# Reordering the start of the kernel: input and constant loads, first LayerNorm tiles, first gate/up units and the first down-weight loads

A Trainium2 kernel in raw Bass for eight cores, reviewed for correctness before it was run.

## The reference

~~~python
import numpy as np
import jax
import jax.numpy as jnp
def _softmax(x, axis=-1):
    return jax.nn.softmax(x, axis=axis)
def _gelu(x):
    return jax.nn.gelu(x, approximate=True)
def _silu(x):
    return jax.nn.silu(x)
def _sigmoid(x):
    return jax.nn.sigmoid(x)
def _layernorm(x, axis=-1, eps=1e-5):
    m = jnp.mean(x, axis=axis, keepdims=True)
    v = jnp.var(x, axis=axis, keepdims=True)
    return (x - m) / jnp.sqrt(v + eps)
def _scatter_add(tgt, idx, src, axis=0):
    return tgt.at[idx].add(src)
def _segment_sum(src, seg, n):
    return jax.ops.segment_sum(src, seg, n)
kernel_name = 'mk_recurrent_d2_jaxref_1024_f71ae9'
def setup_inputs(seed: int = 0):
    np.random.seed(seed)
    _w = jnp.asarray
    def _L0_attn_setup():
        import jax, jax.numpy as jnp
        import numpy as np
        def _parallel_scan_affine(log_a, b):
            T = log_a.shape[1]
            la, bv = (log_a, b)
            stride = 1
            while stride < T:
                la_prev = jnp.roll(la, stride, axis=1).at[:, :stride, :].set(0.0)
                bv_prev = jnp.roll(bv, stride, axis=1).at[:, :stride, :].set(0.0)
                bv = jnp.exp(la) * bv_prev + bv
                la = la + la_prev
                stride *= 2
            return bv
        key = jax.random.key(seed)
        kx, kwz, kwh = jax.random.split(key, 3)
        B, T, D = (4, 4096, 1024)
        x = jax.random.normal(kx, (B, T, D), dtype=jnp.float32)
        Wz = jax.random.normal(kwz, (D, D), dtype=jnp.float32) * 0.02
        bz = jnp.zeros((D,), dtype=jnp.float32)
        Wh = jax.random.normal(kwh, (D, D), dtype=jnp.float32) * 0.02
        bh = jnp.zeros((D,), dtype=jnp.float32)
        return {'x': x, 'Wz': Wz, 'bz': bz, 'Wh': Wh, 'bh': bh}
    _L0_attn_in = _L0_attn_setup()
    def _L0_ffn_setup():
        import jax, jax.numpy as jnp
        import numpy as np
        DIM = 1024
        HIDDEN = 3072
        SCALE = 1.0 / 127.0
        def _dequant(w_int, dtype):
            return w_int.astype(dtype) * jnp.asarray(SCALE, dtype)
        key = jax.random.key(seed)
        k_x, k_g, k_u, k_d = jax.random.split(key, 4)
        x = jax.random.normal(k_x, (4, 2048, DIM), dtype=jnp.float32)
        w_gate = jax.random.randint(k_g, (HIDDEN, DIM), -127, 128, dtype=jnp.int32)
        w_up = jax.random.randint(k_u, (HIDDEN, DIM), -127, 128, dtype=jnp.int32)
        w_down = jax.random.randint(k_d, (DIM, HIDDEN), -127, 128, dtype=jnp.int32)
        return {'x': x, 'w_gate': w_gate, 'w_up': w_up, 'w_down': w_down}
    _L0_ffn_in = _L0_ffn_setup()
    def _L1_attn_setup():
        import jax, jax.numpy as jnp
        import numpy as np
        DIM = 1024
        key = jax.random.key(seed)
        kx, kw = jax.random.split(key)
        x = jax.random.normal(kx, (4, 2048, DIM), dtype=jnp.float32)
        W_qkv = jax.random.normal(kw, (3 * DIM, DIM), dtype=jnp.float32) * DIM ** (-0.5)
        return {'x': x, 'W_qkv': W_qkv}
    _L1_attn_in = _L1_attn_setup()
    def _L1_ffn_setup():
        import jax, jax.numpy as jnp
        import numpy as np
        DIM = 1024
        def _reference_tuple_inner(x, W_r, W_k, W_v, mu_r, mu_k):
            B, T, C = x.shape
            x_prev = jnp.concatenate([jnp.zeros((B, 1, C), x.dtype), x[:, :-1, :]], axis=1)
            xr = mu_r * x + (1.0 - mu_r) * x_prev
            xk = mu_k * x + (1.0 - mu_k) * x_prev
            r = jax.nn.sigmoid(jnp.einsum('btc,dc->btd', xr, W_r))
            k = jnp.einsum('btc,dc->btd', xk, W_k)
            k_act = jnp.square(jax.nn.relu(k))
            out = r * jnp.einsum('btc,dc->btd', k_act, W_v)
            new_state = x[:, -1, :]
            return (out, new_state)
        key = jax.random.key(seed)
        ks = jax.random.split(key, 6)
        B, T, C = (8, 2048, DIM)
        x = jax.random.normal(ks[0], (B, T, C), dtype=jnp.float32)
        s = 1.0 / np.sqrt(C)
        W_r = jax.random.uniform(ks[1], (C, C), jnp.float32, -s, s)
        W_k = jax.random.uniform(ks[2], (C, C), jnp.float32, -s, s)
        W_v = jax.random.uniform(ks[3], (C, C), jnp.float32, -s, s)
        mu_r = jax.random.uniform(ks[4], (C,), jnp.float32)
        mu_k = jax.random.uniform(ks[5], (C,), jnp.float32)
        return {'x': x, 'W_r': W_r, 'W_k': W_k, 'W_v': W_v, 'mu_r': mu_r, 'mu_k': mu_k}
    _L1_ffn_in = _L1_ffn_setup()
    _d = {
        "L0_attn_x": _L0_attn_in["x"],
        "L0_attn_Wz": _L0_attn_in["Wz"],
        "L0_attn_bz": _L0_attn_in["bz"],
        "L0_attn_Wh": _L0_attn_in["Wh"],
        "L0_attn_bh": _L0_attn_in["bh"],
        "L0_ffn_w_gate": _L0_ffn_in["w_gate"],
        "L0_ffn_w_up": _L0_ffn_in["w_up"],
        "L0_ffn_w_down": _L0_ffn_in["w_down"],
        "L1_attn_W_qkv": _L1_attn_in["W_qkv"],
        "L1_ffn_W_r": _L1_ffn_in["W_r"],
        "L1_ffn_W_k": _L1_ffn_in["W_k"],
        "L1_ffn_W_v": _L1_ffn_in["W_v"],
        "L1_ffn_mu_r": _L1_ffn_in["mu_r"],
        "L1_ffn_mu_k": _L1_ffn_in["mu_k"],
    }
    _x0 = _d["L0_attn_x"]
    _d["L0_attn_x"] = jax.random.normal(jax.random.fold_in(jax.random.key(seed), 1), (8, 2048, 1024), dtype=_x0.dtype)
    del _x0
    return _d
def reference(L0_attn_x, L0_attn_Wz, L0_attn_bz, L0_attn_Wh, L0_attn_bh, L0_ffn_w_gate, L0_ffn_w_up, L0_ffn_w_down, L1_attn_W_qkv, L1_ffn_W_r, L1_ffn_W_k, L1_ffn_W_v, L1_ffn_mu_r, L1_ffn_mu_k):
    def _L0_attn_ref(x, Wz, bz, Wh, bh):
        import jax, jax.numpy as jnp
        import numpy as np
        def _parallel_scan_affine(log_a, b):
            T = log_a.shape[1]
            la, bv = (log_a, b)
            stride = 1
            while stride < T:
                la_prev = jnp.roll(la, stride, axis=1).at[:, :stride, :].set(0.0)
                bv_prev = jnp.roll(bv, stride, axis=1).at[:, :stride, :].set(0.0)
                bv = jnp.exp(la) * bv_prev + bv
                la = la + la_prev
                stride *= 2
            return bv
        z = jax.nn.sigmoid(jnp.einsum('btd,ed->bte', x, Wz) + bz)
        h_tilde = jnp.einsum('btd,ed->bte', x, Wh) + bh
        log_a = jnp.log(1.0 - z + 1e-08)
        b = z * h_tilde
        h_out = _parallel_scan_affine(log_a, b)
        return h_out
    def _L0_ffn_ref(x, w_gate, w_up, w_down):
        import jax, jax.numpy as jnp
        import numpy as np
        DIM = 1024
        HIDDEN = 3072
        SCALE = 1.0 / 127.0
        def _dequant(w_int, dtype):
            return w_int.astype(dtype) * jnp.asarray(SCALE, dtype)
        wg = _dequant(w_gate, x.dtype)
        wu = _dequant(w_up, x.dtype)
        wd = _dequant(w_down, x.dtype)
        gate = jnp.einsum('bsd,hd->bsh', x, wg)
        up = jnp.einsum('bsd,hd->bsh', x, wu)
        h = jax.nn.silu(gate) * up
        return jnp.einsum('bsh,dh->bsd', h, wd)
    def _L1_attn_ref(x, W_qkv):
        import jax, jax.numpy as jnp
        import numpy as np
        DIM = 1024
        qkv = jnp.einsum('bnd,ed->bne', x, W_qkv)
        B, N, _ = qkv.shape
        qkv = qkv.reshape(B, N, 3, DIM).transpose(2, 0, 1, 3)
        q, k, v = (qkv[0], qkv[1], qkv[2])
        scale = DIM ** (-0.5)
        attn = jnp.einsum('bnd,bmd->bnm', q * scale, k)
        attn = jax.nn.softmax(attn, axis=-1)
        out = jnp.einsum('bnm,bmd->bnd', attn, v)
        return out
    def _L1_ffn_ref(x, W_r, W_k, W_v, mu_r, mu_k):
        import jax, jax.numpy as jnp
        import numpy as np
        DIM = 1024
        def _reference_tuple_inner(x, W_r, W_k, W_v, mu_r, mu_k):
            B, T, C = x.shape
            x_prev = jnp.concatenate([jnp.zeros((B, 1, C), x.dtype), x[:, :-1, :]], axis=1)
            xr = mu_r * x + (1.0 - mu_r) * x_prev
            xk = mu_k * x + (1.0 - mu_k) * x_prev
            r = jax.nn.sigmoid(jnp.einsum('btc,dc->btd', xr, W_r))
            k = jnp.einsum('btc,dc->btd', xk, W_k)
            k_act = jnp.square(jax.nn.relu(k))
            out = r * jnp.einsum('btc,dc->btd', k_act, W_v)
            new_state = x[:, -1, :]
            return (out, new_state)
        return _reference_tuple_inner(x, W_r, W_k, W_v, mu_r, mu_k)[0]
    x = L0_attn_x
    xn = _layernorm(x, axis=-1)
    s = _L0_attn_ref(xn, L0_attn_Wz, L0_attn_bz, L0_attn_Wh, L0_attn_bh)
    g = _silu(_L0_ffn_ref(xn, L0_ffn_w_gate, L0_ffn_w_up, L0_ffn_w_down))
    x = x + s * g
    xn = _layernorm(x, axis=-1)
    s = _L1_attn_ref(xn, L1_attn_W_qkv)
    g = _silu(_L1_ffn_ref(xn, L1_ffn_W_r, L1_ffn_W_k, L1_ffn_W_v, L1_ffn_mu_r, L1_ffn_mu_k))
    x = x + s * g
    return x
~~~

## The kernel before

This version passed the check below.

~~~python
import collections
import contextlib
import numpy as np
import ml_dtypes
import concourse.bass as bass
import concourse.mybir as mybir
from concourse.bass_utils import run_bass_kernel_spmd
F32 = mybir.dt.float32
BF16 = mybir.dt.bfloat16
I32 = mybir.dt.int32
AF = mybir.ActivationFunctionType
ALU = mybir.AluOpType
AX = mybir.AxisListType
D, T, H = 1024, 2048, 3072
HT = 1024
SP = 512
NC8, NM, NT = 8, 24, 16
QSCALE = float(D) ** -0.5
FSCALE = 1.0 / (127.0 * 127.0)
EPS_LN = 1e-5
EPS_A = 1e-8
XN = 0
HB = XN + 16384
X1 = HB + 24576
XRK = X1 + 16384
TMP = XRK + 16384
WR = TMP + 8192
ZZ = WR + 8192
ST = ZZ + 10240
MD = ST + 2048
COLS = MD + 1024
KACT, WQ, WK = HB, HB + 8192, HB + 16384
PT0, PB = HB, HB + 16384
XRH, XKH = (XRK, X1), (XRK + 8192, X1 + 8192)
WD = ZZ
HS = ZZ + 6144
GG = HS + 2048
AQK = ZZ
class Sem:
    def __init__(self, h, name):
        self.h, self.name, self.n = h, name, 0
class Line:
    def __init__(self, eng, sem=None, own=False):
        self.eng, self.sem, self.own, self.seen = eng, sem, own, {}
    def after(self, *toks):
        if self.own:
            toks += ((self.sem, self.sem.n),)
        for t in toks:
            if t is not None and t[1] > self.seen.get(t[0].name, 0):
                self.eng.wait_ge(t[0].h, t[1])
                self.seen[t[0].name] = t[1]
    def did(self, ins):
        ins.then_inc(self.sem.h, 1)
        self.sem.n += 1
        return (self.sem, self.sem.n)
def build_program():
    nc = bass.Bass("TRN2", target_bir_lowering=False)
    te, ve, se = nc.tensor, nc.vector, nc.scalar
    def din(name, shape, dt):
        return nc.dram_tensor(name, shape, dt, kind="ExternalInput").ap()
    xt = din("xt", [D, T], F32)
    xk = din("xtok", [T, D], F32)
    wz = din("wz", [NC8, 128, D], F32)
    wh = din("wh", [NC8, 128, D], F32)
    cb = din("cb", [128, 32], F32)
    wg = din("wg", [NM, 128, D], I32)
    wu = din("wu", [NM, 128, D], I32)
    wd = din("wd", [NC8, 128, H], I32)
    wqn = din("wqn", [NC8, 128, D], F32)
    wkn = din("wkn", [NC8, 128, D], F32)
    wvt = din("wvt", [NC8, 128, D], F32)
    wr = din("wr", [NC8, 128, D], F32)
    wk = din("wk", [NC8, 128, D], F32)
    wv = din("wv", [NC8, 128, D], F32)
    onesd = din("onesd", [128, 128], BF16)
    identd = din("identd", [128, 128], BF16)
    out = nc.dram_tensor("out", [D, T], F32, kind="ExternalOutput").ap()
    x1s = nc.dram_tensor("x1s", [NC8, 128, T], F32, kind="Internal").ap()
    gs = nc.dram_tensor("gs", [NC8, 128, T], BF16, kind="Internal").ap()
    es = contextlib.ExitStack()
    S = es.enter_context(nc.sbuf_tensor("S", [128, COLS], BF16))
    ones = es.enter_context(nc.sbuf_tensor("ones", [128, 128], BF16))
    ident = es.enter_context(nc.sbuf_tensor("ident", [128, 128], BF16))
    CB = es.enter_context(nc.sbuf_tensor("CB", [128, 64], F32))
    BN = es.enter_context(nc.sbuf_tensor("BN", [128, 16 * 12], F32))
    MV = es.enter_context(nc.sbuf_tensor("MV", [128, 64], F32))
    DG = es.enter_context(nc.sbuf_tensor("DG", [128, 256], BF16))
    PS = es.enter_context(nc.psum_tensor("PS", [128, 4096], F32))
    def bf(col, n):
        return S[:, col:col + n]
    def fp(col, n):
        return S[:, col:col + 2 * n].bitcast(F32)
    def sem(name):
        return Sem(es.enter_context(nc.semaphore(name)), name)
    def sems(name, n):
        return [sem(f"{name}{i}") for i in range(n)]
    PE, DVE, ACT = Line(te, sem("s_pe")), Line(ve, sem("s_dve"), True), Line(se, sem("s_act"), True)
    POOL, SYN = Line(nc.gpsimd), Line(nc.sync)
    def dma(line, dst, src, s):
        line.eng.dma_start(dst, src).then_inc(s.h, 16)
        s.n += 16
        return (s, s.n)
    bank_free = [None] * 8
    ring = collections.deque(range(8))
    def bank():
        b = ring[0]
        ring.rotate(-1)
        PE.after(bank_free[b])
        return b
    def ps(b, n=512):
        return PS[:, b * 512:b * 512 + n]
    def psb(b):
        return PS[:, b * 512:(b + 1) * 512].bitcast(BF16)
    def mms(dst, pairs):
        n = len(pairs)
        for i, (l, r) in enumerate(pairs):
            ins = te.matmul(dst, l, r, start=(i == 0), stop=(i == n - 1))
        return PE.did(ins)
    def mul(o, a, b):
        return DVE.did(ve.tensor_mul(o, a, b))
    def chunks(ap, c):
        return ap.rearrange("p (c j) -> p c j", c=c)
    wseq = []
    w_sem = sems("s_w", 8)
    w_free = [None] * 8
    w_tok = []
    def w_load():
        k = len(w_tok)
        if k < len(wseq):
            POOL.after(w_free[k % 8])
            w_tok.append(dma(POOL, bf(WR + (k % 8) * 1024, 1024), wseq[k], w_sem[k % 8]))
    def w_done(k, tok):
        w_free[k % 8] = tok
        w_load()
    def w_tile(k, c):
        return S[:, WR + (k % 8) * 1024 + c * 128:WR + (k % 8) * 1024 + (c + 1) * 128]
    for h in range(2):
        for m in range(NM):
            wseq += [wg[m], wu[m]]
        for e in range(NC8):
            wseq += [wz[e], wh[e]]
    for h in range(2):
        wseq += [wk[o] for o in range(NC8)]
        for o in range(NC8):
            wseq += [wv[o], wr[o]]
    wpos = 0
    d_sem = sems("s_d", 2)
    d_free = [None, None]
    d_tok = []
    def d_load():
        k = len(d_tok)
        if k < 16:
            POOL.after(d_free[k % 2])
            d_tok.append(dma(POOL, bf(WD + (k % 2) * 3072, 3072), wd[k % 8], d_sem[k % 2]))
    with es:
        c_sem = sem("s_c")
        for dst, src in ((CB[:, 0:32], cb), (ones[:], onesd), (ident[:], identd)):
            c_tok = dma(SYN, dst, src, c_sem)
        NBZ, BH, MUR, MUK, EPS = 32, 8, 16, 24, 40
        xk_sem = sems("s_xk", 8)
        def x_tile(i):
            return fp(X1 + (i % 8) * 2048, 1024)
        xk_tok = [dma(SYN, x_tile(i), xk[i * 128:(i + 1) * 128, :], xk_sem[i]) for i in range(8)]
        for _ in range(8):
            w_load()
        d_load()
        d_load()
        eps_tok = DVE.did(ve.memset(CB[:, EPS:EPS + 1], EPS_LN))
        DVE.after(c_tok)
        nbz_tok = DVE.did(ve.tensor_scalar(CB[:, NBZ:NBZ + 8], CB[:, 0:8], -1.0, None, ALU.mult))
        ACT.after(eps_tok, nbz_tok)
        PE.after(c_tok)
        ln0_tok = {}
        xn_tok = {}
        xnb_free = [None] * 4
        xfree = {}
        def ln0_stats(i):
            DVE.after(xk_tok[i])
            x = x_tile(i)
            b = BN[:, i * 12:i * 12 + 12]
            DVE.did(ve.bn_stats(b[:, 0:6], x[:, 0:512]))
            t = DVE.did(ve.bn_stats(b[:, 6:12], x[:, 512:1024]))
            DVE.after(t)
            ln0_tok[i] = DVE.did(ve.bn_aggr(MV[:, i * 2:i * 2 + 2], b))
        def ln0_rstd(i, n=1):
            var = MV[:, i * 2:(i + n) * 2].rearrange("p (t k) -> p t k", k=2)[:, :, 1:2]
            rs = MV[:, 32 + i:32 + i + n].rearrange("p (t k) -> p t k", k=1)
            ACT.after(ln0_tok[i + n - 1])
            t = ACT.did(se.activation(rs, var, AF.Ln, bias=CB[:, EPS:EPS + 1]))
            ACT.after(t)
            t = ACT.did(se.activation(rs, rs, AF.Exp, scale=-0.5))
            for q in range(i, i + n):
                ln0_tok[q] = t
        def ln0_norm(i):
            xb = bf(XRK + (i % 4) * 1024, 1024)
            DVE.after(ln0_tok[i], xnb_free[i % 4])
            t = DVE.did(ve.tensor_scalar(xb, x_tile(i), MV[:, i * 2:i * 2 + 1], MV[:, 32 + i:33 + i],
                                         ALU.subtract, ALU.mult))
            ln0_tok[i] = t
            xfree[i] = t
            if i + 8 < NT:
                SYN.after(t)
                xk_tok.append(dma(SYN, x_tile(i + 8), xk[(i + 8) * 128:(i + 9) * 128, :], xk_sem[i]))
        def ln0_transpose(i):
            xb = bf(XRK + (i % 4) * 1024, 1024)
            PE.after(ln0_tok[i])
            b = bank()
            for c in range(NC8):
                ins = te.transpose(psb(b)[:, c * 128:(c + 1) * 128], xb[:, c * 128:(c + 1) * 128], ident[:])
            t = PE.did(ins)
            xnb_free[i % 4] = t
            h, off = i // 8, (i % 8) * 128
            dst = chunks(bf(XN + h * 8192, 8192), 8)[:, :, off:off + 128]
            ACT.after(t)
            t = ACT.did(se.activation(dst, chunks(psb(b), 8), AF.Identity))
            bank_free[b] = t
            xn_tok[i] = t
        for i in range(8):
            ln0_stats(i)
            ln0_rstd(i)
            ln0_norm(i)
            if i < 4:
                ln0_transpose(i)
        late0 = collections.deque()
        for i in range(8, NT, 4):
            late0.append(lambda i=i: [ln0_stats(q) for q in range(i, i + 4)])
            late0.append(lambda i=i: (ln0_rstd(i, 4), [ln0_norm(q) for q in range(i, i + 4)]))
            late0.append(lambda: None)
            late0.append(lambda i=i: [ln0_transpose(q) for q in range(i, i + 2)])
            late0.append(lambda i=i: [ln0_transpose(q) for q in range(i + 2, i + 4)])
        hs_free = collections.deque([None] * 4)
        hs_slot = collections.deque(range(4))
        h_tok = {}
        def xn_span(h, c, s):
            return S[:, XN + h * 8192 + c * 1024 + s * 512:XN + h * 8192 + c * 1024 + (s + 1) * 512]
        def gate_up(h, m, s, k):
            PE.after(w_tok[k])
            bg = bank()
            mm = mms(ps(bg), [(w_tile(k, c), xn_span(h, c, s)) for c in range(NC8)])
            q = hs_slot[0]
            hs_slot.rotate(-1)
            sil = bf(HS + q * 512, 512)
            ACT.after(mm, hs_free.popleft())
            at = ACT.did(se.activation(sil, ps(bg), AF.Silu, scale=1.0 / 127.0))
            bank_free[bg] = at
            PE.after(w_tok[k + 1])
            bu = bank()
            mm = mms(ps(bu), [(w_tile(k + 1, c), xn_span(h, c, s)) for c in range(NC8)])
            DVE.after(mm, at)
            vt = mul(bf(HB + m * 1024 + s * 512, 512), sil, ps(bu))
            bank_free[bu] = vt
            hs_free.append(vt)
            h_tok[m, s] = vt
            return mm
        x1_sem = sems("s_x1", 8)
        xs_sem = sems("s_xs", 8)
        x_tok, xs_tok, x1_tok = {}, {}, {}
        g_free = [None, None]
        mix_free = [None, None]
        scan_tok = {}
        CAR = 48
        def x_load(h, e):
            x_tok[h, e] = dma(SYN, fp(X1 + e * 2048, 1024), xt[e * 128:(e + 1) * 128, h * HT:(h + 1) * HT], x1_sem[e])
        def down_mix(h, e, kd, k):
            gslot = GG + (e % 2) * 1024
            PE.after(d_tok[kd])
            gt = None
            for s in range(2):
                b = bank()
                if e == 0:
                    PE.after(h_tok[NM - 1, s])
                mm = mms(ps(b), [(S[:, WD + (kd % 2) * 3072 + m * 128:WD + (kd % 2) * 3072 + (m + 1) * 128],
                                  bf(HB + m * 1024 + s * 512, 512)) for m in range(NM)])
                ACT.after(mm, g_free[e % 2])
                gt = ACT.did(se.activation(bf(gslot + s * 512, 512), ps(b), AF.Silu, scale=FSCALE))
                bank_free[b] = gt
            d_free[kd % 2] = mm
            d_load()
            av = fp(TMP + (e % 2) * 4096, 1024)
            zv = fp(TMP + (e % 2) * 4096 + 2048, 1024)
            PE.after(w_tok[k], w_tok[k + 1])
            for s in range(2):
                c0 = slice(s * 512, (s + 1) * 512)
                b = bank()
                mm = mms(ps(b), [(w_tile(k, c), xn_span(h, c, s)) for c in range(NC8)])
                ACT.after(mm, mix_free[e % 2])
                at = ACT.did(se.activation(av[:, c0], ps(b), AF.Sigmoid, scale=-1.0, bias=CB[:, NBZ + e:NBZ + e + 1]))
                bank_free[b] = at
                b = bank()
                mm = mms(ps(b), [(w_tile(k + 1, c), xn_span(h, c, s)) for c in range(NC8)])
                DVE.after(at)
                zt = DVE.did(ve.tensor_scalar(zv[:, c0], av[:, c0], 1.0, -1.0, ALU.subtract, ALU.mult))
                DVE.after(zt, mm)
                bt = DVE.did(ve.scalar_tensor_tensor(zv[:, c0], ps(b), CB[:, BH + e:BH + e + 1], zv[:, c0],
                                                     ALU.add, ALU.mult))
                bank_free[b] = bt
            w_done(k, mm)
            w_done(k + 1, mm)
            t = DVE.did(ve.tensor_scalar(av, av, EPS_A, None, ALU.add))
            DVE.after(t, bt, scan_tok.get(e))
            init = 0.0 if h == 0 else CB[:, CAR + e:CAR + e + 1]
            t = DVE.did(ve.tensor_tensor_scan(zv, av, zv, init, ALU.mult, ALU.add))
            DVE.after(t)
            if h == 0:
                scan_tok[e] = DVE.did(ve.tensor_copy(CB[:, CAR + e:CAR + e + 1], zv[:, 1023:1024]))
            DVE.after(gt)
            t = mul(zv, zv, bf(gslot, 1024))
            g_free[e % 2] = t
            DVE.after(t, x_tok[h, e])
            x1v = fp(X1 + e * 2048, 1024)
            t = DVE.did(ve.tensor_add(x1v, zv, x1v))
            mix_free[e % 2] = t
            x1_tok[h, e] = t
            SYN.after(t)
            xs_tok[h, e] = dma(SYN, x1s[e, :, h * HT:(h + 1) * HT], x1v, xs_sem[e])
            return mm
        mub, rstd = fp(ST, 512), fp(ST + 1024, 512)
        xn1_tok = {}
        xrk_tok = {}
        def ln1_steps(h, xn_ready):
            XR, XK = XRH[h], XKH[h]
            steps = []
            st = {}
            for s in range(2):
                xv = chunks(fp(X1, 8192), 8)[:, :, s * 512:(s + 1) * 512]
                xb = bf(TMP, 4096)
                sq = bf(TMP + 4096, 4096)
                def cast(xv=xv, xb=xb, sq=sq):
                    DVE.after(x1_tok[h, 7], st.get("tmp"))
                    st["xb"] = DVE.did(ve.tensor_copy(chunks(xb, 8), xv))
                    ACT.after(x1_tok[h, 7], st.get("tmp"))
                    st["sq"] = ACT.did(se.activation(chunks(sq, 8), xv, AF.Square))
                def sums(xb=xb, sq=sq):
                    PE.after(st["xb"])
                    st["bx"] = bank()
                    st["mx"] = mms(ps(st["bx"]), [(ones[:], xb[:, c * 512:(c + 1) * 512]) for c in range(NC8)])
                    PE.after(st["sq"])
                    st["bq"] = bank()
                    st["mq"] = mms(ps(st["bq"]), [(ones[:], sq[:, c * 512:(c + 1) * 512]) for c in range(NC8)])
                def stat():
                    DVE.after(st["mx"], st.get("aff"))
                    t = DVE.did(ve.tensor_scalar(mub, ps(st["bx"]), 1.0 / D, None, ALU.mult))
                    bank_free[st["bx"]] = t
                    DVE.after(t)
                    t = mul(rstd, mub, mub)
                    DVE.after(t, st["mq"])
                    t = DVE.did(ve.scalar_tensor_tensor(rstd, ps(st["bq"]), 1.0 / D, rstd, ALU.mult, ALU.subtract))
                    bank_free[st["bq"]] = t
                    ACT.after(t)
                    t = ACT.did(se.activation(rstd, rstd, AF.Ln, bias=CB[:, EPS:EPS + 1]))
                    ACT.after(t)
                    st["rstd"] = ACT.did(se.activation(rstd, rstd, AF.Exp, scale=-0.5))
                def affine(q, s=s):
                    xq = chunks(fp(X1 + q * 8192, 4096), 4)[:, :, s * 512:(s + 1) * 512]
                    tq = chunks(fp(TMP + q * 4096, 2048), 4)
                    mb = bass.broadcast_tensor_aps(xq, mub.rearrange("p (c j) -> p c j", c=1))[1]
                    rb = bass.broadcast_tensor_aps(xq, rstd.rearrange("p (c j) -> p c j", c=1))[1]
                    dst = chunks(bf(XN + h * 8192 + q * 4096, 4096), 4)[:, :, s * 512:(s + 1) * 512]
                    DVE.after(st["mq"])
                    t = DVE.did(ve.tensor_sub(tq, xq, mb))
                    DVE.after(t, st["rstd"], xn_ready)
                    t = mul(dst, tq, rb)
                    st["tmp"] = st["aff"] = t
                    xn1_tok[h, s] = t
                steps += [cast, lambda: None, sums, stat, lambda: affine(0), lambda: affine(1)]
                steps[-2] = lambda affine=affine: affine(0)
                steps[-1] = lambda affine=affine: affine(1)
            def edge():
                xf = chunks(bf(XN + h * 8192, 8192), 8)[:, :, 0:1]
                DVE.after(xn1_tok[h, 0], xn1_tok[h, 1])
                if h == 1:
                    DVE.after(*[xs_tok[1, e] for e in range(NC8)])
                dst = [chunks(bf(o, 8192), 8)[:, :, 0:1] for o in (XR, XK)]
                mus = [CB[:, o:o + 8].rearrange("p (c j) -> p c j", c=8) for o in (MUR, MUK)]
                if h == 0:
                    for o, mu in zip(dst, mus):
                        mul(o, xf, mu)
                else:
                    pv = chunks(bf(XN, 8192), 8)[:, :, 1023:1024]
                    df = chunks(bf(MD + 1016, 8), 8)
                    t = DVE.did(ve.tensor_sub(df, xf, pv))
                    DVE.after(t)
                    for o, mu in zip(dst, mus):
                        t = mul(o, df, mu)
                        DVE.after(t)
                        DVE.did(ve.tensor_add(o, o, pv))
            def mix(c, part):
                lo, hi = (1, 512) if part == 0 else (512, 1024)
                base = XN + h * 8192 + c * 1024
                x, p = S[:, base + lo:base + hi], S[:, base + lo - 1:base + hi - 1]
                df = S[:, MD:MD + hi - lo]
                DVE.after(xn1_tok[h, part], st.get("md"))
                t = DVE.did(ve.tensor_sub(df, x, p))
                DVE.after(t)
                DVE.did(ve.scalar_tensor_tensor(S[:, XR + c * 1024 + lo:XR + c * 1024 + hi], df,
                                                CB[:, MUR + c:MUR + c + 1], p, ALU.mult, ALU.add))
                t = DVE.did(ve.scalar_tensor_tensor(S[:, XK + c * 1024 + lo:XK + c * 1024 + hi], df,
                                                    CB[:, MUK + c:MUK + c + 1], p, ALU.mult, ALU.add))
                st["md"] = t
                xrk_tok[h, part] = t
            steps.append(edge)
            for part in range(2):
                for c in range(0, NC8, 2):
                    steps.append(lambda c=c, part=part: (mix(c, part), mix(c + 1, part)))
            return collections.deque(steps)
        def step(queue, n=1):
            for _ in range(n):
                if queue:
                    queue.popleft()()
        pe_tok = None
        late1 = None
        for h in range(2):
            order = [(m, s) for m in range(NM) for s in range(2)]
            if h == 0:
                order = [(m, 0) for m in range(3)] + [(m, 1) for m in range(3)] + order[6:]
            for n, (m, s) in enumerate(order):
                k = wpos + 2 * m
                if h == 0 and n == 1:
                    for i in range(4, 8):
                        ln0_transpose(i)
                if m == 0:
                    for i in range(8 * h + 4 * s, 8 * h + 4 * s + 4):
                        PE.after(xn_tok[i])
                mm = gate_up(h, m, s, k)
                if s == 1:
                    w_done(k, mm)
                    w_done(k + 1, mm)
                    if h == 0 and m >= 3:
                        step(late0)
                    elif h == 1:
                        step(late1)
                if h == 0 and not late0 and not x_tok:
                    SYN.after(*xfree.values())
                    for e in range(NC8):
                        x_load(0, e)
                if h == 1 and s == 1 and not late1 and (1, 0) not in x_tok:
                    for e in range(NC8):
                        SYN.after(xs_tok[0, e], xn1_tok[0, 1])
                        x_load(1, e)
            step(late1 if h else late0, 99)
            wpos += 2 * NM
            for e in range(NC8):
                pe_tok = down_mix(h, e, h * 8 + e, wpos + 2 * e)
            wpos += 2 * NC8
            late1 = ln1_steps(h, pe_tok)
            l0_tok = pe_tok
        f_sem = sem("s_fold")
        wvt_sem = sem("s_wvt")
        kt_slot = collections.deque(range(2))
        RS, TS, SG, GO = GG, HS, GG + 1024, ZZ
        r_free = [None] * 2
        t_free = [None] * 2
        go_sem = sems("s_go", 4)
        go_tok = [None] * 4
        g_tok = {}
        kact_tok = {}
        rk_free = [None, None]
        sg_free = None
        ng = 0
        wvt_tok = None
        POOL.after(l0_tok)
        for c in range(NC8):
            dma(POOL, bf(WQ + c * 1024, 1024), wqn[c], f_sem)
            fold_tok = dma(POOL, bf(WK + c * 1024, 1024), wkn[c], f_sem)
        for h in range(2):
            XR, XK = XRH[h], XKH[h]
            for o in range(NC8):
                k = wpos + o
                PE.after(w_tok[k])
                for s in range(2):
                    PE.after(xrk_tok[h, s])
                    b = bank()
                    mm = mms(ps(b), [(w_tile(k, c), S[:, XK + c * 1024 + s * 512:XK + c * 1024 + (s + 1) * 512])
                                     for c in range(NC8)])
                    rt = bf(HS + s * 512, 512)
                    ACT.after(mm, rk_free[s], *t_free)
                    at = ACT.did(se.activation(rt, ps(b), AF.Relu))
                    bank_free[b] = at
                    DVE.after(at)
                    rk_free[s] = kact_tok[s] = mul(bf(KACT + o * 1024 + s * 512, 512), rt, rt)
                w_done(k, mm)
                if h == 0:
                    step(late1)
            wpos += NC8
            for o in range(NC8):
                k = wpos + 2 * o
                PE.after(w_tok[k], w_tok[k + 1])
                bk, vm = [], []
                for s in range(2):
                    PE.after(kact_tok[s])
                    b = bank()
                    vm.append(mms(ps(b), [(w_tile(k, c), S[:, KACT + c * 1024 + s * 512:KACT + c * 1024 + (s + 1) * 512])
                                          for c in range(NC8)]))
                    bk.append(b)
                rtok = []
                for s in range(2):
                    b = bank()
                    mm = mms(ps(b), [(w_tile(k + 1, c), S[:, XR + c * 1024 + s * 512:XR + c * 1024 + (s + 1) * 512])
                                     for c in range(NC8)])
                    ACT.after(mm, r_free[s], *rk_free)
                    rtok.append(ACT.did(se.activation(bf(RS + s * 512, 512), ps(b), AF.Sigmoid)))
                    bank_free[b] = rtok[s]
                w_done(k, mm)
                w_done(k + 1, mm)
                tt = []
                for s in range(2):
                    tv = fp(HS + s * 1024, 512)
                    DVE.after(rtok[s], vm[s], t_free[s])
                    t = mul(tv, bf(RS + s * 512, 512), ps(bk[s]))
                    r_free[s] = bank_free[bk[s]] = t
                    tt.append(t)
                for s in range(2):
                    tv = fp(HS + s * 1024, 512)
                    sg = bf(SG + s * 512, 512)
                    ACT.after(tt[s], t_free[s])
                    at = ACT.did(se.activation(sg, tv, AF.Sigmoid))
                    gq = ng % 4
                    gv = bf(GO + gq * 512, 512)
                    DVE.after(at, go_tok[gq])
                    t_free[s] = mul(gv, tv, sg)
                    SYN.after(t_free[s])
                    go_tok[gq] = dma(SYN, gs[o, :, h * HT + s * SP:h * HT + (s + 1) * SP], gv, go_sem[gq])
                    g_tok[o, h, s] = go_tok[gq]
                    ng += 1
                if h == 0:
                    step(late1, 2)
                    if not late1 and wvt_tok is None:
                        POOL.after(xn1_tok[1, 1])
                        for c in range(NC8):
                            wvt_tok = dma(POOL, bf(TMP + c * 1024, 1024), wvt[c], wvt_sem)
            wpos += 2 * NC8
            rk_pe = mm
        PE.after(fold_tok)
        aq_tok = None
        for c in range(NC8):
            for hf in range(2):
                b = bank()
                mm = mms(ps(b), [(S[:, WQ + e * 1024 + c * 128:WQ + e * 1024 + (c + 1) * 128],
                                  S[:, WK + e * 1024 + hf * 512:WK + e * 1024 + (hf + 1) * 512]) for e in range(NC8)])
                ACT.after(mm, *t_free, *go_tok)
                aq_tok = ACT.did(se.activation(bf(AQK + c * 1024 + hf * 512, 512), ps(b), AF.Identity))
                bank_free[b] = aq_tok
        fold_pe = mm
        VV, YY = X1, XRK
        v_tok = {}
        y_tok = {}
        def xn_tile(tt, c):
            col = XN + (tt // 8) * 8192 + c * 1024 + (tt % 8) * 128
            return S[:, col:col + 128]
        def v_unit(tt, hf):
            PE.after(wvt_tok)
            b = bank()
            mm = mms(ps(b), [(xn_tile(tt, c), S[:, TMP + c * 1024 + hf * 512:TMP + c * 1024 + (hf + 1) * 512])
                             for c in range(NC8)])
            DVE.after(mm, *[xs_tok[1, e] for e in range(NC8)])
            v_tok[tt, hf] = DVE.did(ve.tensor_copy(bf(VV + tt * 1024 + hf * 512, 512), ps(b)))
            bank_free[b] = v_tok[tt, hf]
        def y_unit(e, q):
            PE.after(aq_tok)
            b = bank()
            mm = mms(ps(b), [(S[:, AQK + c * 1024 + e * 128:AQK + c * 1024 + (e + 1) * 128], xn_span(q // 2, c, q % 2))
                             for c in range(NC8)])
            DVE.after(mm)
            y_tok[e, q] = DVE.did(ve.tensor_copy(bf(YY + e * 2048 + q * 512, 512), ps(b)))
            bank_free[b] = y_tok[e, q]
        vq = collections.deque((tt, hf) for tt in range(NT) for hf in range(2))
        for _ in range(8):
            v_unit(*vq.popleft())
        for e in range(NC8):
            y_unit(e, 0)
        ring = collections.deque([6, 7])
        s_free = list(bank_free[0:4])
        p_free = [bank_free[4], bank_free[5]]
        pb_free = [None] * 4
        pt_tok = {}
        pt_free = [None, None]
        XC, GC, RB = WR, WR + 4096, WR + 6144
        OUTC = [ZZ + 8192, ZZ + 9216, ST, ST + 1024]
        xc_sem, gc_sem, o_sem = sems("s_xc", 4), sems("s_gc", 4), sems("s_o", 4)
        xc_tok, gc_tok, o_tok = {}, {}, {}
        fin_free = [None] * 4
        rb_tok = {}
        rbuf_free = [None, None]
        dg_free = [None]
        def fin_load(n):
            q, dc = n // 8, n % 8
            SYN.after(fin_free[n % 4], rk_pe, xs_tok[0, dc], xs_tok[1, dc], g_tok[dc, q // 2, q % 2])
            xc_tok[n] = dma(SYN, fp(XC + (n % 4) * 1024, 512), x1s[dc, :, q * 512:(q + 1) * 512], xc_sem[n % 4])
            gc_tok[n] = dma(SYN, bf(GC + (n % 4) * 512, 512), gs[dc, :, q * 512:(q + 1) * 512], gc_sem[n % 4])
        for n in range(4):
            fin_load(n)
        def mx(j, i):
            return CB[:, 56 + (j % 2) * 4 + i:57 + (j % 2) * 4 + i]
        exp_tok = {}
        def scores(j):
            for e in range(NC8):
                PE.after(y_tok[e, j // 4])
            PE.after(*s_free)
            t = []
            for sp in range(4):
                mm = mms(ps(sp), [(S[:, YY + c * 2048 + j * 128:YY + c * 2048 + (j + 1) * 128],
                                   xn_span(sp // 2, c, sp % 2)) for c in range(NC8)])
                if sp % 2:
                    DVE.after(mm, exp_tok.get(j - 2))
                    t.append(DVE.did(ve.reduce_max(mx(j, sp // 2), PS[:, (sp - 1) * 512:(sp + 1) * 512], axis=AX.X)))
            DVE.after(*t)
            t = DVE.did(ve.tensor_scalar(mx(j, 2), mx(j, 0), mx(j, 1), -QSCALE, ALU.max, ALU.mult))
            ACT.after(t, pb_free[j % 4], fold_pe)
            exp_tok[j] = ACT.did(se.activation(bf(PB + (j % 4) * 2048, 2048), PS[:, 0:2048], AF.Exp, scale=QSCALE,
                                               bias=mx(j, 2), accum_out=mx(j, 3)))
            s_free[:] = [exp_tok[j]]
        def p_transpose(j):
            q, i = j // 4, j % 4
            pb = bf(PB + (j % 4) * 2048, 2048)
            dst = chunks(bf(PT0 + (q % 2) * 8192, 8192), 16)
            PE.after(exp_tok[j])
            for g in range(2):
                PE.after(p_free[g])
                for tt in range(8):
                    ins = te.transpose(psb(4 + g)[:, tt * 128:(tt + 1) * 128],
                                       pb[:, (g * 8 + tt) * 128:(g * 8 + tt + 1) * 128], ident[:])
                t = PE.did(ins)
                DVE.after(t, pt_free[q % 2], fold_pe)
                p_free[g] = DVE.did(ve.tensor_copy(dst[:, g * 8:(g + 1) * 8, i * 128:(i + 1) * 128], chunks(psb(4 + g), 8)))
                pt_tok[j, g] = p_free[g]
            pb_free[j % 4] = t
        dg_tok = {}
        def recip(j):
            q, i = j // 4, j % 4
            DVE.after(exp_tok[j])
            rc = CB[:, 42 + (j % 4):43 + (j % 4)]
            t = DVE.did(ve.reciprocal(rc, mx(j, 3)))
            DVE.after(t, dg_free[0])
            t = DVE.did(ve.tensor_scalar(DG[:, 0:128], ident[:], rc, None, ALU.mult))
            DVE.after(t)
            dg_tok[j] = DVE.did(ve.scalar_tensor_tensor(DG[:, 128:256], ident[:], rc, DG[:, 0:128],
                                                        ALU.mult, ALU.subtract))
        def spread(j):
            q, i = j // 4, j % 4
            b = bank()
            PE.after(dg_tok[j])
            te.matmul(PS[:, b * 512:b * 512 + 128], ones[:], DG[:, 0:128], start=True, stop=False)
            mm = PE.did(te.matmul(PS[:, b * 512:b * 512 + 128], ones[:], DG[:, 128:256], start=False, stop=True))
            dg_free[0] = mm
            DVE.after(mm, rbuf_free[q % 2])
            rb_tok[q] = DVE.did(ve.tensor_copy(fp(RB + (q % 2) * 1024 + i * 256, 128), PS[:, b * 512:b * 512 + 128]))
            bank_free[b] = rb_tok[q]
        def av_unit(q, dc):
            for tt in range(NT):
                PE.after(v_tok[tt, dc // 4])
            for j in range(4 * q, 4 * q + 4):
                PE.after(pt_tok[j, 0], pt_tok[j, 1])
            b = bank()
            mm = mms(ps(b), [(S[:, VV + tt * 1024 + dc * 128:VV + tt * 1024 + (dc + 1) * 128],
                              bf(PT0 + (q % 2) * 8192 + tt * 512, 512)) for tt in range(NT)])
            pt_free[q % 2] = mm
            n = q * 8 + dc
            ov = fp(OUTC[n % 4], 512)
            DVE.after(mm, rb_tok[q], o_tok.get(n - 4))
            t = mul(ov, ps(b), fp(RB + (q % 2) * 1024, 512))
            bank_free[b] = t
            rbuf_free[q % 2] = t
            DVE.after(t, gc_tok[n])
            t = mul(ov, ov, bf(GC + (n % 4) * 512, 512))
            DVE.after(t, xc_tok[n])
            t = DVE.did(ve.tensor_add(ov, ov, fp(XC + (n % 4) * 1024, 512)))
            fin_free[n % 4] = t
            SYN.after(t)
            o_tok[n] = dma(SYN, out[dc * 128:(dc + 1) * 128, q * 512:(q + 1) * 512], ov, o_sem[n % 4])
            if n + 4 < 32:
                fin_load(n + 4)
        for j in range(NT):
            q, i = j // 4, j % 4
            scores(j)
            if j:
                spread(j - 1)
            if q == 0:
                for _ in range(6):
                    v_unit(*vq.popleft())
            else:
                av_unit(q - 1, 2 * i)
                av_unit(q - 1, 2 * i + 1)
            if q < 3:
                y_unit(2 * i, q + 1)
                y_unit(2 * i + 1, q + 1)
            recip(j)
            p_transpose(j)
        spread(NT - 1)
        for dc in range(NC8):
            av_unit(3, dc)
        SYN.after(*[o_tok[n] for n in range(28, 32)])
    return nc
def pack_w(W, nM, nK):
    W = np.asarray(W)
    W4 = W.reshape(nM, 128, nK, 128)
    return np.ascontiguousarray(W4.transpose(0, 3, 2, 1)).reshape(nM, 128, nK * 128)
def cols(v):
    return np.asarray(v, np.float32).reshape(NC8, 128).T
def make_weight_inputs(L0_attn_Wz, L0_attn_bz, L0_attn_Wh, L0_attn_bh,
                       L0_ffn_w_gate, L0_ffn_w_up, L0_ffn_w_down, L1_attn_W_qkv,
                       L1_ffn_W_r, L1_ffn_W_k, L1_ffn_W_v, L1_ffn_mu_r,
                       L1_ffn_mu_k):
    d = {}
    d["wz"] = pack_w(np.asarray(L0_attn_Wz, np.float32), NC8, NC8)
    d["wh"] = pack_w(np.asarray(L0_attn_Wh, np.float32), NC8, NC8)
    d["cb"] = np.ascontiguousarray(np.concatenate(
        [cols(L0_attn_bz), cols(L0_attn_bh), cols(L1_ffn_mu_r), cols(L1_ffn_mu_k)], axis=1))
    d["wg"] = pack_w(np.asarray(L0_ffn_w_gate, np.int32), NM, NC8)
    d["wu"] = pack_w(np.asarray(L0_ffn_w_up, np.int32), NM, NC8)
    d["wd"] = pack_w(np.asarray(L0_ffn_w_down, np.int32), NC8, NM)
    qkv = np.asarray(L1_attn_W_qkv, np.float32)
    d["wqn"] = np.ascontiguousarray(qkv[0:D].reshape(NC8, 128, D))
    d["wkn"] = np.ascontiguousarray(qkv[D:2 * D].reshape(NC8, 128, D))
    d["wvt"] = np.ascontiguousarray(qkv[2 * D:3 * D].T.reshape(NC8, 128, D))
    d["wr"] = pack_w(np.asarray(L1_ffn_W_r, np.float32), NC8, NC8)
    d["wk"] = pack_w(np.asarray(L1_ffn_W_k, np.float32), NC8, NC8)
    d["wv"] = pack_w(np.asarray(L1_ffn_W_v, np.float32), NC8, NC8)
    d["onesd"] = np.ones((128, 128), dtype=ml_dtypes.bfloat16)
    d["identd"] = np.eye(128, dtype=ml_dtypes.bfloat16)
    return d
def kernel(L0_attn_x, L0_attn_Wz, L0_attn_bz, L0_attn_Wh, L0_attn_bh,
           L0_ffn_w_gate, L0_ffn_w_up, L0_ffn_w_down, L1_attn_W_qkv,
           L1_ffn_W_r, L1_ffn_W_k, L1_ffn_W_v, L1_ffn_mu_r, L1_ffn_mu_k):
    x = np.asarray(L0_attn_x, np.float32)
    B = x.shape[0]
    assert B == 8
    base = make_weight_inputs(L0_attn_Wz, L0_attn_bz, L0_attn_Wh, L0_attn_bh,
                              L0_ffn_w_gate, L0_ffn_w_up, L0_ffn_w_down,
                              L1_attn_W_qkv, L1_ffn_W_r, L1_ffn_W_k, L1_ffn_W_v,
                              L1_ffn_mu_r, L1_ffn_mu_k)
    in_maps = []
    for c in range(B):
        m = dict(base)
        m["xt"] = np.ascontiguousarray(x[c].T)
        m["xtok"] = np.ascontiguousarray(x[c])
        in_maps.append(m)
    nc = build_program()
    res = run_bass_kernel_spmd(nc, in_maps, core_ids=list(range(8)))
    outs = [np.ascontiguousarray(np.asarray(r["out"]).T) for r in res.results]
    return np.stack(outs, axis=0).astype(np.float32)
~~~

## The change

The change shortens the time until the first gate/up matmul. The first four token tiles and the identity go first on the sync queue, the weight loads start behind the third tile, and tiles 4 to 7 are normalised between the first four gate/up units. The waits for constants needed only later (`CB`, `ones`), the negated bias and the two down-weight prefetches move behind unit 7. The first units now run four `s=0` halves and then four `s=1` halves, so that all eight weight slots are in use while the second half of `xn` is prepared.

~~~diff
--- before.py
+++ after.py
@@ -152,25 +152,31 @@
         if k < 16:
             POOL.after(d_free[k % 2])
             d_tok.append(dma(POOL, bf(WD + (k % 2) * 3072, 3072), wd[k % 8], d_sem[k % 2]))
     with es:
-        c_sem = sem("s_c")
-        for dst, src in ((CB[:, 0:32], cb), (ones[:], onesd), (ident[:], identd)):
-            c_tok = dma(SYN, dst, src, c_sem)
+        c_sem, i_sem = sem("s_c"), sem("s_i")
+        xk_sem = sems("s_xk", 8)
         NBZ, BH, MUR, MUK, EPS = 32, 8, 16, 24, 40
-        xk_sem = sems("s_xk", 8)
         def x_tile(i):
             return fp(X1 + (i % 8) * 2048, 1024)
-        xk_tok = [dma(SYN, x_tile(i), xk[i * 128:(i + 1) * 128, :], xk_sem[i]) for i in range(8)]
+        xk_tok = []
+        def xk_load(i):
+            xk_tok.append(dma(SYN, x_tile(i), xk[i * 128:(i + 1) * 128, :], xk_sem[i % 8]))
+        xk_load(0)
+        i_tok = dma(SYN, ident[:], identd, i_sem)
+        for i in range(1, 4):
+            xk_load(i)
+        c_tok = dma(SYN, CB[:, 0:32], cb, c_sem)
+        c_tok = dma(SYN, ones[:], onesd, c_sem)
+        POOL.after(xk_tok[2])
         for _ in range(8):
             w_load()
-        d_load()
-        d_load()
+        SYN.after(w_tok[1])
+        for i in range(4, 8):
+            xk_load(i)
         eps_tok = DVE.did(ve.memset(CB[:, EPS:EPS + 1], EPS_LN))
-        DVE.after(c_tok)
-        nbz_tok = DVE.did(ve.tensor_scalar(CB[:, NBZ:NBZ + 8], CB[:, 0:8], -1.0, None, ALU.mult))
-        ACT.after(eps_tok, nbz_tok)
-        PE.after(c_tok)
+        ACT.after(eps_tok)
+        PE.after(i_tok)
         ln0_tok = {}
         xn_tok = {}
         xnb_free = [None] * 4
         xfree = {}
@@ -199,9 +205,9 @@
             ln0_tok[i] = t
             xfree[i] = t
             if i + 8 < NT:
                 SYN.after(t)
-                xk_tok.append(dma(SYN, x_tile(i + 8), xk[(i + 8) * 128:(i + 9) * 128, :], xk_sem[i]))
+                xk_load(i + 8)
         def ln0_transpose(i):
             xb = bf(XRK + (i % 4) * 1024, 1024)
             PE.after(ln0_tok[i])
             b = bank()
@@ -214,14 +220,20 @@
             ACT.after(t)
             t = ACT.did(se.activation(dst, chunks(psb(b), 8), AF.Identity))
             bank_free[b] = t
             xn_tok[i] = t
-        for i in range(8):
+        for i in range(4):
             ln0_stats(i)
             ln0_rstd(i)
-            ln0_norm(i)
-            if i < 4:
-                ln0_transpose(i)
+            if i:
+                ln0_norm(i - 1)
+                ln0_transpose(i - 1)
+        ln0_norm(3)
+        ln0_transpose(3)
+        early0 = [lambda: (ln0_stats(4), ln0_stats(5)),
+                  lambda: (ln0_stats(6), ln0_stats(7), ln0_rstd(4, 4)),
+                  lambda: [ln0_norm(q) for q in range(4, 8)],
+                  lambda: [ln0_transpose(q) for q in range(4, 8)]]
         late0 = collections.deque()
         for i in range(8, NT, 4):
             late0.append(lambda i=i: [ln0_stats(q) for q in range(i, i + 4)])
             late0.append(lambda i=i: (ln0_rstd(i, 4), [ln0_norm(q) for q in range(i, i + 4)]))
@@ -411,22 +423,29 @@
         late1 = None
         for h in range(2):
             order = [(m, s) for m in range(NM) for s in range(2)]
             if h == 0:
-                order = [(m, 0) for m in range(3)] + [(m, 1) for m in range(3)] + order[6:]
+                order = [(m, 0) for m in range(4)] + [(m, 1) for m in range(4)] + order[8:]
             for n, (m, s) in enumerate(order):
                 k = wpos + 2 * m
-                if h == 0 and n == 1:
-                    for i in range(4, 8):
-                        ln0_transpose(i)
                 if m == 0:
                     for i in range(8 * h + 4 * s, 8 * h + 4 * s + 4):
                         PE.after(xn_tok[i])
                 mm = gate_up(h, m, s, k)
+                if h == 0 and n < 4:
+                    early0[n]()
+                if h == 0 and n == 7:
+                    DVE.after(c_tok)
+                    nbz_tok = DVE.did(ve.tensor_scalar(CB[:, NBZ:NBZ + 8], CB[:, 0:8], -1.0, None, ALU.mult))
+                    ACT.after(nbz_tok)
+                    PE.after(c_tok)
+                    POOL.after(mm)
+                    d_load()
+                    d_load()
                 if s == 1:
                     w_done(k, mm)
                     w_done(k + 1, mm)
-                    if h == 0 and m >= 3:
+                    if h == 0 and m >= 4:
                         step(late0)
                     elif h == 1:
                         step(late1)
                 if h == 0 and not late0 and not x_tok:
~~~

## The check

The check is the build for the chip, then a run in the instruction-level simulator with its race detector on. The run must end, and the outputs must be finite and agree with the reference within bounds. The ways it can end:

A. it passes
B. a data race: two accesses to the same memory (SBUF, PSUM or DRAM) that nothing orders, a PSUM bank conflict among them
C. a semaphore race: a wait that different increments can meet, or an increment or clear that is not ordered with a wait and can change what the wait sees
D. deadlock or hang: instructions wait on each other for ever, whether the build finds the cycle, the simulator stops, or the run times out
E. NaN or inf turns up in an output or on the way
F. wrong values: finite, but they differ from the reference by more than the check allows
G. a read of memory that was never written or still holds another tile's data, or an access out of bounds
H. the build refuses the kernel: no space, an operand or instruction that the hardware rules do not allow, or a check of the builder such as low-precision accumulation
I. the chip stops the program with an error

## The review, before the run

**Constants.** `c_sem` now carries two DMAs. `c_tok` ends at 32, which needs both of them; `ident` has its own `i_sem` at 16.
- PE waits for `i_tok` before the first transpose.
- `ones` is first used in `sums`, after `PE.after(c_tok)` at `n == 7`.
- `CB[:, 0:32]` is first read by the `nbz` operation, directly after `DVE.after(c_tok)`. ACT waits for `nbz_tok` before any `down_mix`.
- EPS (column 40) is covered by `ACT.after(eps_tok)` and is disjoint from the CB DMA (columns 0 to 31).

**Least trusted: `ident` read by DVE in `recip`.** The old `DVE.after(c_tok)` covered it; DVE now never waits for `i_sem`. The order is transitive: DMA, then `PE.after(i_tok)`, then every later PE token, then `DVE.after(mm, at)` in `gate_up`. The old version already relied on this shape. DVE writes `GO` (= ZZ) over `WD`, whose DMA was waited for only by PE. This is ordered.

**Semaphore reuse with two waiters.** POOL waits for `xk_sem[2]` ≥ 16, and `xk_load(10)` raises it again. SYN issues that load after waiting for `w_tok[1]`, which POOL issued after its own wait, so the increment follows the wait.

SYN waits for `w_sem[1]` ≥ 16, and `w_load(9)` raises it again. That load waits for unit 4's `mm`, which needs `xn_tok[4]`, then norm 4, then `xk_tok[4]`, which SYN issued after its wait. Both are closed.

**xk indices.** The append order is 0, 1–3, 4–7, then 8–11 from norms 0–3 and 12–15 from norms 4–7. List index therefore equals tile. `xk_sem[i % 8]` matches the old choice. Each reload follows `SYN.after(t)` of the tile's last reader.

**Weight ring.** Units 0–3 read k = 0..7, and exactly eight loads were issued. At n = 4..7, `w_done` frees 0..7 in order and loads 8..15 into the same slots. Unit 8 is (4,0) and needs k = 8 and 9, loaded at n = 4. `order[8:]` starts at (4,0), so no unit is lost or repeated.

**LayerNorm pipeline.**
- DVE order is s0 s1 n0 s2 n1 s3 n2 n3; ACT order is r0 r1 c0 r2 c1 r3 c2 c3. No wait points forward into a cycle.
- New overlap: `bn_aggr(i+1)` writes MV columns 2i+2 and 2i+3 while ACT reads 2i+1 and writes 32+i. These are disjoint.
- `ln0_rstd(4, 4)` reads columns 9, 11, 13, 15, all written by stats 4–7. It writes 36–39, and norms 4–7 wait for it.
- Norms 4–7 wait for `xnb_free` from transposes 0–3.
- The transposes run after unit 3, before (0,1) waits for `xn_tok[4..7]`. ACT writes `xn` columns 512–1023 while PE reads 0–511.

**PSUM.** Transposes 0–3 use banks 0–3; units 0–3 use 4/5, 6/7, 0/1, 2/3; transposes 4–7 use 4–7. Each `bank()` waits for `bank_free`, set by the reader. Groups start with `start=True`, and eight transposes fill the whole bank.

**Down weights.** Both `d_load` calls come after `POOL.after(mm)` and fill `d_tok[0]` and `d_tok[1]` long before `down_mix`. `WD` ends at ZZ+6144, where `HS` begins.

**late0.** Ten steps run at m = 4..13, below 24. `x_load` still follows all sixteen `xfree` tokens.

**Startup deadlock.** SYN waits for weight 1, POOL waits for tile 2, and tile 2 was issued by SYN before its wait. There is no cycle. Unit 0 on PE needs tiles 0–3 and weights 0 and 1.

**Numerics.** The arithmetic is the same; only the batching of rstd for tiles 4–7 differs.

Chances: A 93%, B 2%, C 2%, D 1%, E 0.5%, F 0.5%, G 0.5%, H 0.4%, I 0.1%.

Forecast: A.

## The result

The version passed the check. It also gave the right result on a Trainium2 chip.

## Which parts matter

Each of these was run through the same check:

- the change without its part at lines 203 to 203 (from `xk_tok.append(dma(SYN, x_tile(i + 8), xk[(i + 8) * 128:(i + 9) * 128, `) of the kernel before: passed the check

## Why

The evidence is one passing run of the whole change, a right result on a Trainium2 chip, and one run with a part left out. The reasons below come from the code.

**Deadlock at the start.** SYN's stream issues tiles 0 to 3, then waits at `SYN.after(w_tok[1])`, then issues tiles 4 to 7. POOL waits at `POOL.after(xk_tok[2])` before its eight `w_load` calls. Tile 2 precedes SYN's wait, so POOL can start, weight 1 lands and SYN continues.

The pattern is general: every `after` names a token that an earlier line has already recorded, or None, which is skipped, and each engine's stream is filled in code order. Code order is therefore a valid execution order, and no circle of waits can arise. Naming `xk_tok[4]` at POOL's line, before it is made, would fail as a Python index error (not run).

**Semaphores with new waiters.** POOL's wait for 16 on `xk_sem[2]` is over before `xk_load(10)` adds to it. SYN issues that load after waiting for weight 1, which POOL issued after its own wait. SYN's wait for 16 on `w_sem[1]` is over before load 9. That load follows the unit at `n == 4`, which needs `xn_tok[4]`, hence tile 4, which SYN issued after its wait.

**Constants.** `ident` has its own semaphore, so `PE.after(i_tok)` at 16 means that DMA alone. Had it stayed on `c_sem` with a wait at 16, increments from the other DMAs could have filled the count (not run). `cb` and `ones` share `c_sem`, but `c_tok` stands at 32, which needs both.

The negated bias reads `CB[:, 0:8]` directly after `DVE.after(c_tok)`. Without that wait no wait on `c_sem` would order the DMA before this read, because `PE.after(c_tok)` only comes later (not run). DVE's read of `ident` in `recip` has no wait of its own on `i_sem`. It is ordered through PE: `PE.after(i_tok)` precedes the transposes, and DVE later waits on PE tokens, as in `DVE.after(mm, at)`.

**Weight ring.** Units 0 to 3 read weights 0 to 7 and fill all eight slots. Units 4 to 7 then free them in order, bringing in 8 to 15. Unit 8 is (4, 0) and needs weights 8 and 9, loaded after unit 4.

With `range(5)` in the reordered prefix, unit 4 would name `w_tok[8]` before it exists, and the build would stop (not run). With `order[6:]` left unchanged, (3, 0) and (3, 1) would run twice, and the repeats would use slots already handed to weights 14 and 15 (not run).

**Tiles 4 to 7.** `early0` runs after units 0 to 3, so `xn_tok[4]` to `xn_tok[7]` exist when (0, 1) asks for them. The transposes write columns 512 to 1023 of each chunk, while the `s = 0` units read 0 to 511. Their banks 4 to 7 were last used by units 0 and 1, and `bank()` waits for `bank_free`.

**Down weights.** Both `d_load` calls now follow `POOL.after(mm)` at `n == 7`, still ahead of the first `PE.after(d_tok[kd])`.

**The left-out part.** Keeping the old append line passed. For the indices it serves, below 8, `xk_sem[i]` and `xk_sem[(i + 8) % 8]` are the same semaphore. This run shows only that the pass does not depend on this line; the equivalence is read from the code.

No run removed any of the new waits, so which are necessary and which are covered by other paths is not settled by a run. Whether the reordering saves time is not shown either.

## On a chip

The chip gave the right result, so here the pass carried over, though how many runs or timings that covers is not shown. A simulator pass alone may leave open how DMA completions interleave: the Trainium skill, on the page "DMA: Bandwidth & Descriptors", says the engines of one DMA finish independently and that two DMAs in flight on one semaphore can fill each other's count. By the code, the change adds no sharing of this kind: `c_sem` carried three DMAs before and carries two now, and it is waited for only at its full total.

## The review in hindsight

The forecast of A was right. The deciding step was to treat each semaphore that gained a second waiter as its own case and follow the chain to the next increment: "so the increment follows the wait" for `xk_sem[2]`, and unit 4's `mm` back to `xk_tok[4]` for `w_sem[1]`. Choosing the `ident` read in `recip` as the least trusted place was also sound. It is the one reader whose direct wait the change removed, and the review closed it through PE's wait and later PE tokens.

The counts for the weight ring and the PSUM banks were worked out with numbers and agree with the code.

The deadlock argument covered only the circle between SYN and POOL, what unit 0 needs, and the LayerNorm order. A shorter and wider argument was available: waits only name tokens already recorded in code order. This is a gap in generality and does not affect the verdict.

## What to carry to other kernels

When loads are reordered and an engine gains a wait on an existing DMA semaphore, find the next increment of that semaphore and trace a chain to it from the new wait, or from the completion of the DMA that the wait counts, so that the two DMAs are not in flight together. When a DMA is split from a group that is in flight together on one semaphore, give it its own semaphore or keep waiting for the group's full total, because a partial count then does not say whose data has landed. For every reader that loses its direct wait, write down the path through other engines that still orders it. When a prefix of units is lengthened, count its ring slots and check that the rest of the order starts exactly after it.
